# A change to a kernel

A Trainium2 kernel in Tile. Each change is traced through the code before it is run; then its result is given, and at the end why.

## The inputs

From the reference program:

~~~python
kernel_name = 'mk_seq_preln_d2_jaxref_r8_1abd85'
~~~

The reference program's inputs, by name, type and shape:

~~~text
L0_attn_z: float32 [2, 1024, 128]
L0_attn_wq: float32 [128, 64]
L0_attn_wk: float32 [128, 64]
L0_attn_wv: float32 [128, 64]
L0_attn_fcq_w: float32 [64, 1024]
L0_attn_fcq_b: float32 [1024]
L0_attn_fck_w: float32 [64, 1024]
L0_attn_fck_b: float32 [1024]
L0_attn_fcv_w: float32 [64, 1024]
L0_attn_fcv_b: float32 [1024]
L0_attn_fco_w: float32 [1024, 128]
L0_attn_fco_b: float32 [128]
L0_ffn_router_w: float32 [8, 128]
L0_ffn_up_proj: float32 [8, 128, 256]
L0_ffn_down_proj: float32 [8, 128, 128]
L1_attn_W_kv_down: float32 [128, 128]
L1_attn_W_k_up: float32 [128, 128]
L1_attn_W_v_up: float32 [128, 128]
L1_attn_W_q: float32 [128, 128]
L1_attn_W_q_rope: float32 [128, 32]
L1_attn_W_k_rope: float32 [128, 32]
L1_attn_W_o: float32 [128, 128]
L1_ffn_Wr1: float32 [128, 32]
L1_ffn_br1: float32 [32]
L1_ffn_Wr2: float32 [32, 8]
L1_ffn_br2: float32 [8]
L1_ffn_Ws1: float32 [128, 512]
L1_ffn_bs1: float32 [512]
L1_ffn_Ws2: float32 [512, 128]
L1_ffn_bs2: float32 [128]
L1_ffn_We1: float32 [8, 128, 512]
L1_ffn_be1: float32 [8, 512]
L1_ffn_We2: float32 [8, 512, 128]
L1_ffn_be2: float32 [8, 128]
~~~

## The kernel

This version passes the check below. Parts that the changes do not touch are left out, as marked.

~~~python
# ... lines 1 to 5 stand in the diff
from concourse.bass_types import dram_disjoint_views
from concourse._compat import with_exitstack
from concourse.masks import make_identity
F32 = mybir.dt.float32
I32 = mybir.dt.int32
U32 = mybir.dt.uint32
AF = mybir.ActivationFunctionType
ALU = mybir.AluOpType
AX = mybir.AxisListType
ET = mybir.EngineType
P = 128
C = 128
NB = 2
T = 1024
NT = T // P
QB = 512
NQB = T // QB
TPB = QB // P
# ... lines 24 to 26 left out
H1, D1, DR = 16, 8, 32
NE = 8
NI = 4
def sorted_tiles(nt):
    return (2 * nt * 128 - NE) // 128 + NE
NS = sorted_tiles(NT)
def bc(ap, shape):
    return ap.to_broadcast(list(shape))
@with_exitstack
def two_layers(ctx, tc, a, out):
    nc = tc.nc
    const = ctx.enter_context(tc.tile_pool(name="const", bufs=1))
    psum = {}
    def enter_psum(stack, ns, nt, na):
        for k, bufs in (("s", ns), ("t", nt), ("a", na)):
            psum[k] = stack.enter_context(tc.tile_pool(name=f"ps{k}", bufs=bufs, space=bass.MemoryType.PSUM))
    small = ctx.enter_context(tc.tile_pool(name="small", bufs=4))
    def wide():
        return psum["s"].tile([P, 2 * QB], F32, tag="s", name="ps_s")
    def bank():
        return psum["t"].tile([P, QB], F32, tag="t", name="ps_t")
    def acc_bank():
        return psum["a"].tile([P, QB], F32, tag="a", name="ps_a")
# ... lines 50 to 54 left out
    xs = []
    for b in range(NB):
# ... lines 57 to 60 left out
        xs.append(xb)
    ident = const.tile([P, P], F32, tag="ident", name="ident")
    make_identity(nc, ident)
# ... lines 64 to 70 left out
    f0w = late0.enter_context(tc.tile_pool(name="f0w", bufs=1, side="right"))
    enter_psum(ctx, 2, 3, 1)
    def root(r, v, gap=1):
        n = r.shape[1]
        w, z = [small.tile([P, NT], F32, tag=f"rt{k}", name=f"rt{k}", bufs=1)[:, :n] for k in range(2)]
        nc.vector.tensor_scalar(w, v, EPS, None, ALU.add)
        nc.gpsimd.tensor_tensor(r, w, bc(neg_half, [P, n]), ALU.pow)
        for _ in range(gap):
            yield
        nc.vector.tensor_tensor(z, r, r, ALU.mult)
        nc.vector.tensor_tensor(z, z, w, ALU.mult)
        nc.vector.tensor_scalar(z, z, -0.5, 1.5, ALU.mult, ALU.add)
        nc.vector.tensor_tensor(r, r, z, ALU.mult)
    def shift(mv, rstd):
        nm = small.tile([P, NT], F32, tag="shift", name="shift", bufs=2)[:, :rstd.shape[1]]
        nc.vector.scalar_tensor_tensor(nm, mv[:, :, 0], -1.0, rstd, ALU.mult, ALU.mult)
        return nm
    def layernorm_steps(b, pool, got, bufs=2, tag="lnT", first=False, gap=1):
        xb = xs[b]
        stats = small.tile([P, NT, 6], F32, tag="bnst", name="bnst", bufs=2)
        mv = small.tile([P, NT, 2], F32, tag="bnmv", name="bnmv", bufs=2)
        for t in range(NT):
            nc.vector.bn_stats(stats[:, t, :], xb[:, t, :])
            nc.vector.bn_aggr(mv[:, t, :], stats[:, t, :])
            if t % 2 == 1:
                yield
        rstd = small.tile([P, NT], F32, tag="rstd", name="rstd", bufs=2)
        if first:
            nc.scalar.activation(rstd, mv[:, :, 1], AF.Sqrt, bias=eps_col)
            nc.vector.reciprocal(rstd, rstd)
        else:
            yield from root(rstd, mv[:, :, 1], gap)
            nm = shift(mv, rstd)
# ... lines 104 to 123 left out
    def picks(lg, nt, softmax_of_top, hots, gates):
# ... lines 125 to 130 left out
        mx, ssum, rs = t2("r_mx"), t2("r_sum"), t2("r_rs")
        nc.vector.tensor_reduce(mx[:, :, 0], lg, AX.X, ALU.max)
        nc.vector.tensor_tensor(lg, lg, bc(mx, shape), ALU.subtract)
# ... lines 134 to 136 left out
        nc.vector.tensor_reduce(ssum[:, :, 0], pr, AX.X, ALU.add)
        nc.vector.reciprocal(rs, ssum)
        nc.vector.tensor_tensor(pr, pr, bc(rs, shape), ALU.mult)
        def pick(values, tag, hot):
            m, r = t2(f"r_m{tag}"), t2(f"r_k{tag}")
            eq = t3("r_eq")
            nc.vector.tensor_reduce(m[:, :, 0], values, AX.X, ALU.max)
            nc.vector.tensor_tensor(eq, values, bc(m, shape), ALU.is_equal)
            nc.vector.tensor_tensor(eq, eq, rank, ALU.mult)
            nc.vector.tensor_reduce(r[:, :, 0], eq, AX.X, ALU.max)
            nc.vector.tensor_tensor(hot, eq, bc(r, shape), ALU.is_equal)
# ... lines 148 to 150 left out
        rest = t3("r_rest")
        nc.vector.scalar_tensor_tensor(rest, hots[0], -2.0, pr, ALU.mult, ALU.add)
        m2 = pick(rest, "2", hots[1])
# ... lines 154 to 156 left out
        if softmax_of_top:
            nc.vector.tensor_tensor(den, m2, m1, ALU.subtract)
            nc.scalar.activation(g2, den, AF.Exp, scale=0.5)
            nc.vector.tensor_scalar(den, g2, 1.0, None, ALU.add)
            nc.vector.reciprocal(g1, den)
            nc.vector.tensor_tensor(g2, g2, g1, ALU.mult)
        else:
            nc.vector.tensor_tensor(den, m1, m2, ALU.add)
            nc.vector.reciprocal(den, den)
            nc.vector.tensor_tensor(g1, m1, den, ALU.mult)
            nc.vector.tensor_tensor(g2, m2, den, ALU.mult)
    def gates0(b, got):
        ps = bank()
# ... lines 170 to 176 left out
        yield from picks(lg, NT, False, [hot1, hot2], [g1, g2])
        shape = [P, NT, NE]
        gate = small.tile(shape, F32, tag="gate0", name="gate0", bufs=NB)
        nc.vector.tensor_tensor(hot1, hot1, bc(g1, shape), ALU.mult)
        nc.vector.tensor_tensor(gate, hot2, bc(g2, shape), ALU.mult)
        nc.vector.tensor_tensor(gate, gate, hot1, ALU.add)
        got.append(gate)
    def route0(b, pool, tag, bufs, got, gap):
        yield from layernorm_steps(b, pool, got, bufs, tag, gap=gap)
        yield
        yield from gates0(b, got)
    def experts0(b, got, temp):
        units = [(n, e) for n in range(NQB) for e in range(NE)]
        begun = []
        def step(begin=True):
            lnT, gate = got
            fresh = int(begin and len(units) > 0)
            if fresh:
                n, e = units.pop(0)
                s = wide()
                for k in range(2):
                    nc.tensor.matmul(s[:, k * QB:(k + 1) * QB], up0[:, e, k * P:(k + 1) * P],
                                     lnT[:, n * QB:(n + 1) * QB], start=True, stop=True)
                h = temp[0]()
                nc.scalar.activation(h, s[:, :QB], AF.Silu)
                nc.vector.tensor_tensor(h, h, s[:, QB:], ALU.mult)
                begun.append((n, e, h))
            if len(begun) > fresh:
                n, e, h = begun.pop(0)
                ps = bank()
# ... lines 207 to 210 left out
                nc.vector.tensor_tensor(o, ps.rearrange("p (t c) -> p t c", c=C),
                                        bc(gate[:, n * TPB:(n + 1) * TPB, e:e + 1], [P, TPB, C]), ALU.mult)
                xv = xs[b][:, n * TPB:(n + 1) * TPB, :]
                nc.gpsimd.tensor_tensor(xv, xv, o, ALU.add)
            return len(units) + len(begun)
        return step
    def places(hots, got):
        nt = hots.shape[2]
        ns = sorted_tiles(nt)
        shape = [P, nt, NE]
        hot = small.tile([P, NT, NE], F32, tag="s_hot", name="s_hot", bufs=1)[:, :nt, :]
        nc.vector.tensor_tensor(hot, hots[:, 0], hots[:, 1], ALU.add)
        below = f1.tile([P, QB], F32, tag="r1", name="below")[:, :P]
        nc.vector.tensor_scalar(below, upper, 0.0, None, ALU.is_lt)
        yield
# ... lines 226 to 241 stand in the diff
        upto = small.tile([P, 1, NE], F32, tag="s_up", name="s_up", bufs=1)
        nc.vector.tensor_tensor(wide_e, bc(count, square), bc(steps128[:, :, :NE], square), ALU.is_gt)
        nc.vector.tensor_reduce(tiles, wide_e, AX.X, ALU.add)
        nc.vector.tensor_tensor(wide_e, bc(tiles.unsqueeze(1), square), before, ALU.mult)
        nc.vector.tensor_reduce(upto[:, 0, :], wide_e, AX.X, ALU.add)
        base = small.tile([P, 1, NE], F32, tag="s_bs", name="s_bs", bufs=1)
        nc.vector.tensor_tensor(base[:, 0, :], upto[:, 0, :], tiles, ALU.subtract)
        nc.vector.scalar_tensor_tensor(pos, bc(base, shape), float(P), pos, ALU.mult, ALU.add)
        yield
        rows = small.tile([P, 2 * NT], F32, tag="s_rw", name="s_rw", bufs=1)[:, :2 * nt].rearrange("p (k t) -> p k t", k=2)
        for k in range(2):
            nc.vector.tensor_tensor(hots[:, k], hots[:, k], pos, ALU.mult)
            nc.vector.tensor_reduce(rows[:, k], hots[:, k], AX.X, ALU.add)
        ge = small.tile([1, NS, NE], F32, tag="s_ge", name="s_ge", bufs=1)[:, :ns, :]
        ef = small.tile([1, NS], F32, tag="s_ef", name="s_ef", bufs=1)[:, :ns]
        ei = small.tile([1, NS], I32, tag="s_ei", name="s_ei", bufs=2)[:, :ns]
        nc.vector.tensor_tensor(ge, bc(nth[:, :ns].unsqueeze(2), [1, ns, NE]), bc(upto[:1], [1, ns, NE]), ALU.is_ge)
        nc.vector.tensor_reduce(ef, ge, AX.X, ALU.add)
        nc.vector.tensor_scalar(ei, ef, float(NE - 1), None, ALU.min)
        got += [rows, ei]
    def tokens_of(rows, gates, got):
        nt = rows.shape[2]
        ns = sorted_tiles(nt)
        n = 2 * nt
        rows = rows.rearrange("p k t -> p (k t)")
        ge = f1.tile([P, QB], F32, tag="r1", name="ge")[:, :n * (ns + 1)].rearrange("p (n s) -> p n s", n=n)
        nc.vector.tensor_tensor(ge, bc(rows.unsqueeze(2), [P, n, ns + 1]),
                                bc(steps128[:, :, :ns + 1], [P, n, ns + 1]), ALU.is_ge)
        low = small.tile([P, 2 * NT], F32, tag="s_lo", name="s_lo", bufs=1)[:, :n]
        nc.vector.tensor_reduce(low, ge[:, :, 1:], AX.X, ALU.add)
        nc.vector.scalar_tensor_tensor(low, low, -float(P), rows, ALU.mult, ALU.add)
        yield
        tile_hot = a1.tile([P, 2 * QB], F32, tag="hs", name="hot")[:, :2 * n * ns].rearrange("p (n o s) -> p n o s", n=n, o=2)
        nc.vector.tensor_tensor(tile_hot[:, :, 0, :], ge[:, :, :ns], ge[:, :, 1:], ALU.subtract)
        shape = [P, nt, ns]
        for k in range(2):
            th = tile_hot[:, k * nt:(k + 1) * nt]
            nc.vector.tensor_tensor(th[:, :, 1, :], th[:, :, 0, :], bc(gates[:, k].unsqueeze(2), shape), ALU.mult)
            nc.vector.tensor_tensor(th[:, :, 0, :], th[:, :, 0, :], bc(number[:, k, :nt].unsqueeze(2), shape), ALU.mult)
        yield
        place_hot = f1.tile([P, 2 * NT, P], F32, tag="place_hot", name="place_hot")
        for c in range(0, n, TPB):
            w = min(TPB, n - c)
            nc.vector.tensor_tensor(place_hot[:, c:c + w, :], bc(place.unsqueeze(1), [P, w, P]),
                                    bc(low[:, c:c + w].unsqueeze(2), [P, w, P]), ALU.is_equal)
# ... lines 287 to 294 stand in the diff
        idx = small.tile([P, NS], F32, tag="s_ix", name="s_ix", bufs=2)[:, :ns]
        nc.vector.scalar_tensor_tensor(idx, row, 0.0, nobody[:, :ns], ALU.is_equal, ALU.mult)
        to = small.tile([P, NS], U32, tag="s_to", name="s_to", bufs=NB)[:, :ns]
        nc.vector.scalar_tensor_tensor(to, row, -1.0, idx, ALU.add, ALU.add)
        idx = small.tile([P, NS], F32, tag="s_ix", name="s_ix", bufs=2)[:, :ns]
        nc.vector.tensor_scalar(idx, row, float(T), -float(T), ALU.is_gt, ALU.mult)
        nc.vector.scalar_tensor_tensor(idx, row, -1.0, idx, ALU.add, ALU.add)
        token = small.tile([P, NS], U32, tag="s_id", name="s_id", bufs=NB)[:, :ns]
        nc.vector.tensor_scalar(token, idx, 0.0, None, ALU.max)
        got += [token, to, gate]
    routed0 = {0: [], 1: []}
    with ExitStack() as st:
        w0 = st.enter_context(tc.tile_pool(name="w0", bufs=1))
        a0 = st.enter_context(tc.tile_pool(name="a0", bufs=1))
        dr = st.enter_context(tc.tile_pool(name="dr0", bufs=2, space=bass.MemoryType.DRAM))
        NP = H0 // 2
# ... lines 311 to 316 left out
        bias = {}
        for k in "qkv":
            bias[k] = load(w0, f"b{k}", [P, NP], a[f"fc{k}"][D0:D0 + 1, :].rearrange("o (j p) -> p (o j)", p=P),
# ... lines 320 to 323 left out
        before = const.tile([P, NE, NE], F32, tag="before", name="before")
# ... lines 325 to 329 left out
        nc.vector.tensor_tensor(before, bc(rank3[:, :1, :], [P, NE, NE]), rank3.rearrange("p e r -> p r e"), ALU.is_ge)
# ... lines 331 to 333 left out
        def latents(b):
            got = []
            yield from layernorm_steps(b, a0, got, first=(b == 0))
# ... lines 337 to 340 left out
            for n in range(NQB):
                yield
                cols = slice(n * QB, (n + 1) * QB)
                ps = bank()
# ... lines 345 to 347 left out
            ps = bank()
            for t in range(NT):
                nc.tensor.matmul(ps[:, t * D0:(t + 1) * D0], lnT[:, t * P:(t + 1) * P], wv, start=True, stop=True)
            nc.scalar.copy(zv.rearrange("p t d -> p (t d)"), ps)
        def output_weights():
            fcvT = w0.tile([P, NP, D0], F32, tag="fcvT", name="fcvT")
            ps = bank()
            for j in range(NP):
                nc.tensor.transpose(ps[:, j * D0:(j + 1) * D0], fcv[:, j * P:(j + 1) * P], ident[:D0, :D0])
            nc.vector.tensor_copy(fcvT.rearrange("p j d -> p (j d)"), ps)
            for n in range(2):
                yield
                ps = bank()
# ... lines 361 to 366 left out
                nc.scalar.copy(wout[:, n * NP // 2:(n + 1) * NP // 2, :], ps.rearrange("p (j c) -> p j c", c=C))
        def output_bias():
            ps = bank()
            for j in range(NP):
                nc.tensor.matmul(ps[:1, :C], bias["v"][:, j:j + 1], fco[:, j, :],
                                 start=(j == 0), stop=(j == NP - 1))
            row = w0.tile([1, C], F32, tag="obrow", name="obrow")
            nc.vector.tensor_tensor(row, ps[:1, :C], fco_b, ALU.add)
            ps = bank()
            nc.tensor.matmul(ps[:, :C], ones_row, row, start=True, stop=True)
            full = w0.tile([P, C], F32, tag="obias", name="obias")
            nc.vector.tensor_copy(full, ps[:, :C])
            return full
        pairs = {}
        def project_qk(b, pr, n):
# ... lines 382 to 385 left out
            z, cols = lat[b][0], slice(n * QB, (n + 1) * QB)
            got = []
            for h in range(2):
                ps = bank()
# ... lines 390 to 392 left out
            nc.vector.tensor_scalar(qk[:, 0, cols], got[0], bias["q"][:, pr:pr + 1], 1.0 / math.sqrt(D0),
                                    ALU.add, ALU.mult)
            nc.scalar.activation(qk[:, 1, cols], got[1], AF.Identity, bias=bias["k"][:, pr:pr + 1])
        units = [(b, pr, qt) for b in range(NB) for pr in range(NP) for qt in range(NT)]
        N = len(units)
        probs, probsT, sums, recips, accs, aoTs = {}, {}, {}, {}, {}, {}
# ... lines 399 to 412 left out
        def exponentials(i, s, nmx):
            b, pr, qt = units[i]
            if qt == 0:
                sums[b, pr] = small.tile([P, 2, NT], F32, tag="ssum0", name="ssum0", bufs=3)
# ... lines 417 to 422 left out
        def reciprocals(key):
            rs = small.tile([P, 2, NT], F32, tag="rs0", name="rs0", bufs=2)
            nc.vector.reciprocal(rs, sums.pop(key))
            return rs
        def scale(key, rs):
# ... lines 428 to 433 left out
            flat = dr.tile([2, T], F32, tag="flat", name="flat")
# ... lines 435 to 439 left out
        def fill(i, f):
            h, half = f // 2, f % 2
# ... lines 442 to 446 left out
        def evict(i, f, ps, copy):
            h, half = f // 2, f % 2
            copy(probsT[i][h][:, half * TPB:(half + 1) * TPB, :], ps.rearrange("p (j q) -> p j q", q=P))
        def values(i):
            b, pr, qt = units[i]
            key = b, pr, qt // TPB
# ... lines 453 to 475 left out
        with tc.manual_schedule(engines={ET.PE, ET.DVE, ET.Activation}):
# ... lines 477 to 483 left out
            routing = route0(0, f0w, "lnT", 1, routed0[0], 1)
            temp = [lambda: a0.tile([P, T], F32, tag="pT", name="h0", bufs=6)[:, :QB],
                    lambda: a0.tile([P, T], F32, tag="p", name="o0", bufs=4)[:, :QB]]
            experts = experts0(0, routed0[0], temp)
            for i in range(N + 3):
# ... lines 489 to 504 left out
                if done:
                    rs = reciprocals(done)
# ... lines 507 to 516 left out
                after = (b, pr + 1) if pr + 1 < NP else (b + 1, 0)
# ... lines 518 to 554 left out
    for o in range(2):
        rows, rot = slice(o * 64, o * 64 + 32), slice(o * 64 + 32, o * 64 + 64)
# ... lines 557 to 565 left out
    a1 = ctx.enter_context(tc.tile_pool(name="a1", bufs=1))
# ... lines 567 to 569 left out
    def prepare(b):
        got = []
        yield from layernorm_steps(b, a1, got, 1, gap=1 if b else 5)
# ... lines 573 to 581 left out
        def rotated(k, src, scale, keep, bufs):
            w = wqk1[k].rearrange("c m o d -> c m (o d)")
            keep[b] = o = [a1.tile([P, T], F32, tag=f"{k}{g}", name=f"{k}{g}", bufs=bufs) for g in range(2)]
            for n in range(NQB):
                cols = slice(n * QB, (n + 1) * QB)
                rot = a1.tile([P, QB], F32, tag="rot", name="rot", bufs=2)
                for m, dst, table in ((2, rot, sinT), (0, o[0][:, cols], cosT), (1, o[1][:, cols], cosT)):
                    yield
                    ps = bank()
                    nc.tensor.matmul(ps, w[:, m, :], src[:, cols], start=True, stop=True)
                    nc.vector.scalar_tensor_tensor(dst, ps, scale, table[:, cols], ALU.mult, ALU.mult)
                    if m < 2:
                        nc.gpsimd.tensor_tensor(o[m][:, cols], o[m][:, cols], rot, ALU.add)
        def queries():
            yield from rotated("q", lnT, 1.0 / math.sqrt(D1 + DR), qTs, 1)
        if b == 0:
            yield from queries()
        yield from latents()
        yield from rotated("k", ckvs[b], 1.0, kTs, 2)
        if b:
            yield from queries()
    def mask_queries(b, qt):
        qm = a1.tile([P, 8, P], F32, tag="qm", name="qm", bufs=2)
        for g in range(2):
            nc.gpsimd.tensor_tensor(qm[:, g * 4:(g + 1) * 4, :],
                                    bc(qTs[b][g][:, qt * P:(qt + 1) * P].unsqueeze(1), [P, 4, P]),
                                    bc(hmask.unsqueeze(2), [P, 4, P]), ALU.mult)
        qms[b, qt] = qm
    def spread_values(b):
        for n in range(NQB):
            ps = bank()
# ... lines 613 to 616 left out
            for h in range(4):
                nc.vector.tensor_copy(vx[:, n * TPB:(n + 1) * TPB, :, h * 32:h * 32 + D1],
                                      ps.rearrange("p (t g h d) -> p t g h d", t=TPB, g=4, d=D1)[:, :, :, h, :])
    with tc.manual_schedule(engines={ET.PE, ET.DVE, ET.Activation, ET.Pool}):
        temp[:] = [lambda: a1.tile([P, 2 * T], F32, tag="pT", name="h0", bufs=2)[:, :QB],
                   lambda: a1.tile([P, 2 * T], F32, tag="p", name="o0", bufs=2)[:, :QB]]
        routing = route0(1, a1, "k0", 2, routed0[1], 5)
        while experts():
            for _ in range(2):
                next(routing, None)
        for _ in routing:
# ... lines 628 to 630 left out
        experts = experts0(1, routed0[1], temp)
        experts()
        while experts():
            for _ in range(2):
                left += next(steps, 1) is None
        for _ in steps:
# ... lines 637 to 640 left out
    w2 = ctx.enter_context(tc.tile_pool(name="w2", bufs=1, side="right"))
# ... lines 642 to 644 left out
    bs1 = load(w2, "bs1", [P, NI], a["bs1"], nc.gpsimd)
    be1 = load(w2, "be1", [P, NE * NI], a["be1"].rearrange("p e i -> p (e i)"), nc.gpsimd)
    bs1h = w2.tile([P, NI], F32, tag="bs1h", name="bs1h")
    nc.gpsimd.tensor_scalar(bs1h, bs1, 0.5, None, ALU.mult)
    be2 = load(w2, "be2", [P, NE * C], bc(a["be2"].rearrange("(o e) c -> o (e c)", o=1), [P, NE * C]), nc.gpsimd)
    bs2 = load(w2, "bs2", [P, C], bc(a["bs2"].rearrange("c o -> o c"), [P, C]), nc.gpsimd)
    ws1 = load(w2, "ws1", [C, NI * P], a["ws1"], nc.gpsimd)
    ws2 = load(w2, "ws2", [P, NI, C], a["ws2"].rearrange("(i p) c -> p i c", p=P), nc.gpsimd)
    we1 = load(w2, "we1", [C, NE * NI * P], a["we1"].rearrange("e c d -> c e d"), nc.gpsimd)
    we2 = load(w2, "we2", [P, NE * NI * C], a["we2"].rearrange("e (i p) c -> p (e i) c", p=P), nc.gpsimd)
    f1 = ctx.enter_context(tc.tile_pool(name="f1", bufs=1, side="right"))
    dr1 = ctx.enter_context(tc.tile_pool(name="dr1", bufs=1, space=bass.MemoryType.DRAM))
    normed, results, views = [], [], []
    for b in range(NB):
        normed.append(dr1.tile([T, C], F32, tag="normed", name="normed", bufs=NB))
        results.append(nc.dram_tensor(f"results{b}", (2 * T + NS * P, C), F32).ap())
        views.append(dram_disjoint_views(results[b], NS))
    upper = load(w2, "upper", [P, P], a["c_causal"], nc.gpsimd)
    ones = w2.tile([P, P], F32, tag="ones", name="ones")
    nc.gpsimd.memset(ones, 1.0)
# ... lines 665 to 671 left out
    def route1(b, t0, nt, tag_y, tag_n):
        if t0 == 0:
            y = a1.tile([P, T], F32, tag=tag_y, name="y1", bufs=1 if tag_y == "ckv" else 2)
            ys[b] = y.rearrange("p (t c) -> p t c", c=C)
            norms[b] = a1.tile([C, T], F32, tag=tag_n, name="lnT1", bufs=1 if tag_n == "lnT" else 2)
            gains[b] = small.tile([P, 2, NT], F32, tag="s_g", name="s_g", bufs=NB)
            hots[b] = small.tile([P, 2, NT, NE], F32, tag="s_h", name="s_h", bufs=NB)
        y, lnT = ys[b], norms[b]
        tiles = slice(t0, t0 + nt)
        cols = slice(t0 * P, (t0 + nt) * P)
        n = nt * P
        mv = small.tile([P, NT, 2], F32, tag="bnmv", name="bnmv", bufs=2)
        stats = small.tile([P, NT, 6], F32, tag="bnst", name="bnst", bufs=2)
        for t in range(t0, t0 + nt):
            nc.vector.bn_stats(stats[:, t, :], xs[b][:, t, :])
# ... lines 687 to 693 stand in the diff
                                 scale=rstd[:, q:q + 1])
        yield
        ps = bank()
        for q in range(nt):
            t = t0 + q
            nc.tensor.transpose(ps[:, q * P:(q + 1) * P], y[:, t, :], ident)
        nc.scalar.copy(lnT[:, cols], ps[:, :n])
        if nt > 1:
            nc.sync.dma_start(out=normed[b][t0 * P:(t0 + nt) * P, :].rearrange("(t p) c -> p t c", p=P),
                              in_=y[:, tiles, :])
        nc.gpsimd.tensor_tensor(xs[b][:, tiles, :], xs[b][:, tiles, :], bc(bs2.unsqueeze(1), [P, nt, C]), ALU.add)
        yield
        r1 = f1.tile([P, QB], F32, tag="r1", name="r1")
        nc.vector.memset(r1[32:33, :n], 1.0)
        ps = bank()
        nc.tensor.matmul(ps[:32, :n], wr1, lnT[:, cols], start=True, stop=True)
        nc.vector.tensor_scalar(r1[:32, :n], ps[:32, :n], br1, 0.0, ALU.add, ALU.max)
        yield
        ps = bank()
        for q in range(nt):
            nc.tensor.matmul(ps[:, q * NE:(q + 1) * NE], r1[:33, q * P:(q + 1) * P], wr2, start=True, stop=True)
        logits = small.tile([P, NT, NE], F32, tag="r_lg", name="r_lg", bufs=1)[:, :nt, :]
        nc.vector.tensor_copy(logits, ps[:, :nt * NE].rearrange("p (t e) -> p t e", e=NE))
        yield from picks(logits, nt, True, [hots[b][:, k, tiles, :] for k in range(2)],
                         [gains[b][:, k, tiles].unsqueeze(2) for k in range(2)])
        yield
    def send1(b, nt):
        got = []
        yield from places(hots[b][:, :, :nt], got)
        rows, tiles_of[b] = got
        yield
        got = []
# ... lines 726 to 740 stand in the diff
        def fetch(s0):
            got[s0] = f1.tile([P, TPB, C], F32, tag="back", name="back", bufs=2)
            for s in range(s0, min(s0 + TPB, ns)):
                nc.gpsimd.indirect_dma_start(
                    out=got[s0][:, s - s0, :], out_offset=None, in_=normed[b][:nt * P, :],
                    in_offset=bass.IndirectOffsetOnAxis(ap=token[:, s:s + 1], axis=0))
        def turn(s0):
            n = min(TPB, ns - s0)
            _, v = nc.values_load_multi_w_load_instructions(
                tiles_of[b][:, s0:s0 + n], engines={ET.PE, ET.DVE}, min_val=0, max_val=NE - 1,
                skip_runtime_bounds_check_because="a count that is limited to NE - 1")
            vals.update(zip(range(s0, s0 + n), v))
            ps = bank()
            for q in range(n):
                nc.tensor.transpose(ps[:, q * P:(q + 1) * P], got[s0][:, q, :], ident)
            xT[s0] = f1.tile([C, TPB * P], F32, tag="xT1", name="xT1", bufs=2)
            nc.scalar.copy(xT[s0][:, :n * P], ps[:, :n * P])
            if s0 and s0 + TPB < ns:
# ... lines 759 to 819 stand in the diff
        nc.sync.dma_start(out=out[b, rows, :].rearrange("(t p) c -> p t c", p=P), in_=xs[b][:, t0:t0 + nt, :])
    def combine1(b, nt):
        z = a1.tile([P, 2, NT, C], F32, tag="pT", name="z", bufs=2)
        groups = [(t0, min(TPB, nt - t0)) for t0 in range(0, nt, TPB)]
        for t0, n in groups:
            for k in range(2):
                rows = k * T + t0 * P
                nc.sync.dma_start(out=z[:, k, t0:t0 + n], in_=results[b][rows:rows + n * P, :].rearrange("(t p) c -> p t c", p=P))
        for _ in range(4):
            yield
        for t0, n in groups:
            yield
            xv = xs[b][:, t0:t0 + n, :]
            for k in range(2):
                nc.vector.tensor_tensor(xv, z[:, k, t0:t0 + n], xv, ALU.add)
            store(b, t0, n)
# ... lines 836 to 852 stand in the diff
                    nc.tensor.matmul(ps[:, q * C:(q + 1) * C], hs[:, i, q * P:(q + 1) * P], ws2[:, 2 * i2 + i, :],
                                     start=(i == 0), stop=(i == 1))
            nc.vector.scalar_tensor_tensor(xv, ps, 0.5, xv, ALU.mult, ALU.add)
            yield
    with ExitStack():
        units = [(b, qt, pr) for b in range(NB) for qt in range(NT) for pr in range(8)]
        N = len(units)
        probs, probsT, sums, recips, accs, outs = {}, {}, {}, {}, {}, {}
        def short(i):
            return i < N and units[i][1] < TPB
        def scores(i):
            b, qt, pr = units[i]
            nk = (qt + 1) * P
            if short(i):
                both = wide()
                s = [both[:, h * QB:(h + 1) * QB] for h in range(2)]
            else:
                s = [wide(), wide()]
            for n in range((nk + QB - 1) // QB):
                w = min(QB, nk - n * QB)
                for h in range(2):
                    rows = slice(h * 64, h * 64 + 64)
                    nc.tensor.matmul(s[h][:, n * QB:n * QB + w], qms[b, qt][rows, pr, :],
                                     kTs[b][pr // 4][rows, n * QB:n * QB + w], start=True, stop=True)
            return s
        def maximum(i, s, to):
            nk = (units[i][1] + 1) * P
            nmx = small.tile([P, 1], F32, tag="nmx", name="nmx", bufs=4)
            nc.vector.tensor_tensor_reduce(to[:, :nk], s[:, :nk], cmask[:, T - nk:], -1.0, 3e38,
                                           ALU.add, ALU.min, nmx)
            return nmx
        def maxima(i, s):
            if short(i):
                return s, [maximum(i, s[h], s[h]) for h in range(2)]
            p = a1.tile([P, 2, T], F32, tag="p", name="p", bufs=2)
            return [p[:, h, :] for h in range(2)], [maximum(i, s[h], p[:, h, :]) for h in range(2)], p
        def exponentials(i, s, nmx, p=None):
            b, qt, pr = units[i]
            nk = (qt + 1) * P
            if pr == 0:
                sums[b, qt] = small.tile([P, H1], F32, tag="ssum1", name="ssum1", bufs=2)
            if p is None:
                p = a1.tile([P, 2, T], F32, tag="p", name="p", bufs=2)
            probs[i] = p
            for h in range(2):
                head = pr // 4 * 8 + h * 4 + pr % 4
                nc.scalar.activation(p[:, h, :nk], s[h][:, :nk], AF.Exp, bias=nmx[h], scale=-1.0,
                                     accum_out=sums[b, qt][:, head:head + 1])
        def blocks(i):
            return [(h, j) for h in range(2) for j in range(units[i][1] + 1)]
        def fill(i, f):
            ps = bank()
            for c, (h, j) in enumerate(blocks(i)[4 * f:4 * f + 4]):
                nc.tensor.transpose(ps[:, c * P:(c + 1) * P], probs[i][:, h, j * P:(j + 1) * P], ident)
            return ps
        def evict(i, f, ps, copy):
# ... lines 909 to 925 stand in the diff
        def values(i):
            b, qt, pr = units[i]
            if pr == 0:
                accs[b, qt] = acc_bank()
            acc = accs[b, qt]
            for j in range(qt + 1):
                for h in range(2):
                    g = pr // 4 * 2 + h
                    k = j % 2
                    to = (g + 2 * k) % 4
                    nc.tensor.matmul(acc[to * 32:(to + 1) * 32, k * P:(k + 1) * P],
# ... lines 937 to 939 left out
            if pr == 7:
                n = min(2, qt + 1) * P
                aoT = small.tile([H1 * D1, 2 * P], F32, tag="ao1", name="ao1", bufs=1)
                nc.vector.tensor_tensor(aoT[:, :n], acc[:, :n], recips.pop((b, qt))[:, :n], ALU.mult)
                outs[b, qt] = aoT
        def project_out(b, qt):
            ps = bank()
            aoT = outs.pop((b, qt))
            for k in range(min(2, qt + 1)):
                nc.tensor.matmul(ps[:, :C], aoT[:, k * P:(k + 1) * P], wo1[:, k, :], start=(k == 0),
                                 stop=(k == min(1, qt)))
            xv = xs[b][:, qt, :]
# ... lines 952 to 967 stand in the diff
            for i in range(N + 3):
                ends = units[i - 1][:2] if 1 <= i <= N and units[i - 1][2] == 7 else None
                ahead = short(i) and short(i + 1)
                if i < N and i not in issued:
                    if ahead:
                        issue(i)
                    else:
# ... lines 975 to 980 stand in the diff
                    probsT[i - 1] = a1.tile([P, 2 * NT, P], F32, tag="pT", name="pT", bufs=2)
                    for f in range(nf):
                        ps.append(fill(i - 1, f))
                        if f == 0 and not short(i - 1):
                            evict(i - 1, 0, ps[0], nc.scalar.copy)
                if i < N:
                    if i in issued:
# ... lines 988 to 995 stand in the diff
                        turn = nf == 1 and i % 2 == 0
                        evict(i - 1, 0, ps[0], nc.scalar.copy if turn else nc.vector.tensor_copy)
                        if nf > 1:
                            evict(i - 1, 1, ps[1], nc.scalar.copy)
# ... lines 1000 to 1015 stand in the diff
                    b, qt, pr = units[i]
                    if b == 0 and qt >= 2 and (i % 2 or qt >= NT - 2) and (left > 6 or (qt, pr) >= (NT - 2, 3)):
                        next(steps, None)
                        left -= 1
                    if (b, qt, pr) == (0, NT - 1, 4):
                        for _ in steps:
                            pass
                    if qt + 1 < NT and pr == 0:
                        mask_queries(b, qt + 1)
                    elif b + 1 < NB and (qt, pr) == (NT - 1, 5):
# ... lines 1026 to 1043 stand in the diff
                pass
            store(1, NT - 1, 1)
def _arrays(i):
    import numpy as np
    def row(v):
        return np.asarray(v).reshape(1, -1)
    def rotary(w):
        w = np.asarray(w)
        return [w, w[:, DR // 2:], w[:, :DR // 2]]
    def heads_and_rotary(w, r):
# ... lines 1054 to 1057 left out
    f1 = {k: np.asarray(i[f"L1_ffn_{k}"]) for k in
          ("Wr1", "br1", "Wr2", "br2", "Ws1", "bs1", "Ws2", "bs2", "We1", "be1", "We2", "be2")}
    a = {
# ... lines 1061 to 1067 left out
        "wr1": f1["Wr1"], "br1": f1["br1"].reshape(-1, 1),
        "wr2": np.concatenate([f1["Wr2"], row(f1["br2"])], 0),
        "ws1": f1["Ws1"], "bs1": f1["bs1"].reshape(NI, P).T, "ws2": f1["Ws2"], "bs2": f1["bs2"].reshape(-1, 1),
        "we1": f1["We1"], "be1": f1["be1"].reshape(NE, NI, P).transpose(2, 0, 1),
        "we2": f1["We2"], "be2": f1["be2"],
# ... lines 1073 to 1081 left out
    for h in range(8):
        hmask[h * D1:(h + 1) * D1, h] = 1.0
    hmask[64:] = 1.0
    a["c_hmask"] = hmask
    a["c_causal"] = np.triu(np.full((P, P), NEG, f), 1)
    a["c_rank"] = np.broadcast_to(np.arange(NE, 0, -1).astype(f), (P, NT, NE))
    return {k: np.ascontiguousarray(v) for k, v in a.items()}
def kernel(**inputs):
    import concourse.bacc as bacc
    from concourse.bass_utils import run_bass_kernel_spmd
# ... lines 1092 to 1100 left out
~~~

## The check

Each version is built for the chip and then run in the instruction-level simulator with its race detector on. The run must end, and the outputs must be finite and agree with the reference within bounds. A version can fail by a data race, a semaphore race, a deadlock, NaN or inf, wrong values, a read of memory that it has not written, or a refusal by the build. The simulator fills memory that was never written with NaN and refuses most reads of bytes that still belong to an earlier tile. Tile gives a tile its slot at its first write; tiles of one tag take their slots in the order in which the code first writes them, while other ready work may be reordered; a deadlock over slots is found when the kernel is built. The race detector takes semaphore waits and drains, with what follows from them, as order. Queue order serves between TensorE's matmuls and transposes, except in the row-tile case below; on another engine it does not order a compute instruction's write after an earlier compute instruction's read, whatever the distance. It also counts as data races, when nothing orders them, two engines on one PSUM bank and 32-partition quadrant, reads included; two matmuls from different row tiles of one tiling mode into one bank and quadrant; and two Pool instructions in which different Q7 cores both read or both write the same 16 partitions, the cores being counted from each operand's start partition. A wait on an engine's compute instruction covers its earlier compute instructions. Most reads of SBUF or PSUM bytes last written under another tensor's name are refused, padding included.

## Change 1, to the kernel above

~~~diff
--- before.py
+++ after.py
@@ -1,5 +1,6 @@
 import math
 from contextlib import ExitStack
+from itertools import chain
 import concourse.bass as bass
 import concourse.tile as tile
 from concourse import mybir
@@ -226,16 +227,16 @@
         flat = hot.rearrange("p t e -> p (t e)")
         n = nt * NE
         ps = bank()
-        nc.tensor.matmul(ps[:, :n], below, flat, start=True, stop=False)
-        for d in range(1, nt):
-            nc.tensor.matmul(ps[:, d * NE:n], ones, flat[:, :n - d * NE], start=False, stop=(d == nt - 1))
-        total = bank()
-        nc.tensor.matmul(total[:, :n], ones, flat, start=True, stop=True)
-        count = small.tile([P, NE, 1], F32, tag="s_cnt", name="s_cnt", bufs=1)
-        nc.vector.tensor_reduce(count[:, :, 0], total[:, :n].rearrange("p (t e) -> p e t", e=NE), AX.X, ALU.add)
-        pos = small.tile([P, NT, NE], F32, tag="s_pos", name="s_pos", bufs=1)[:, :nt, :]
-        nc.vector.tensor_copy(pos, ps[:, :n].rearrange("p (t e) -> p t e", e=NE))
-        yield
+        nc.tensor.matmul(ps[:, :n], below, flat, start=True, stop=True)
+        nc.tensor.matmul(ps[:, n:2 * n], ones, flat, start=True, stop=True)
+        both = small.tile([P, 2, NT, NE], F32, tag="s_pos", name="s_pos", bufs=1)[:, :, :nt, :]
+        nc.vector.tensor_copy(both, ps[:, :2 * n].rearrange("p (k t e) -> p k t e", k=2, e=NE))
+        pos, upto_tile = both[:, 0], both[:, 1]
+        for t in range(1, nt):
+            nc.vector.tensor_tensor(upto_tile[:, t, :], upto_tile[:, t, :], upto_tile[:, t - 1, :], ALU.add)
+        yield
+        nc.vector.tensor_tensor(pos[:, 1:, :], pos[:, 1:, :], upto_tile[:, :nt - 1, :], ALU.add)
+        count = upto_tile[:, nt - 1, :].unsqueeze(2)
         square = [P, NE, NE]
         wide_e = small.tile(square, F32, tag="s_sq", name="s_sq", bufs=1)
         tiles = small.tile([P, NE], F32, tag="s_tl", name="s_tl", bufs=1)
@@ -287,8 +288,13 @@
             yield
         at = bank()
         for c in range(n):
-            nc.tensor.matmul(at[:, :2 * ns], place_hot[:, c, :], tile_hot[:, c].rearrange("p o s -> p (o s)"),
+            nc.tensor.matmul(at[:2 * ns, :P], tile_hot[:, c].rearrange("p o s -> p (o s)"), place_hot[:, c, :],
                              start=(c == 0), stop=(c == n - 1))
+        atT = f1.tile([P, QB], F32, tag="r1", name="atT")[:2 * ns, :P]
+        nc.scalar.copy(atT, at[:2 * ns, :P])
+        yield
+        at = bank()
+        nc.tensor.transpose(at[:, :2 * ns], atT, ident[:2 * ns, :2 * ns])
         gate = small.tile([P, NS], F32, tag="s_gt", name="s_gt", bufs=NB)[:, :ns]
         nc.scalar.copy(gate, at[:, ns:2 * ns])
         row = at[:, :ns]
@@ -687,7 +693,7 @@
             nc.vector.bn_aggr(mv[:, t, :], stats[:, t, :])
         yield
         rstd = small.tile([P, NT], F32, tag="rstd", name="rstd", bufs=2)[:, tiles]
-        yield from root(rstd, mv[:, tiles, 1])
+        yield from root(rstd, mv[:, tiles, 1], 6 if nt == 1 else 1)
         nm = shift(mv[:, tiles], rstd)
         for q in range(nt):
             nc.scalar.activation(y[:, t0 + q, :], xs[b][:, t0 + q, :], AF.Identity, bias=nm[:, q:q + 1],
@@ -726,15 +732,17 @@
         yield from tokens_of(rows, gains[b][:, :, :nt], got)
         rows_of[b] = got
         yield
-    def hidden1(ps, bias):
+    def biased1(ps, bias):
         h = f1.tile([P, NI * P], F32, tag="h1", name="h1", bufs=3)
         nc.vector.tensor_tensor(h.rearrange("p (f t) -> p f t", f=NI), ps.rearrange("p (f t) -> p f t", f=NI),
                                 bc(bias.unsqueeze(2), [P, NI, P]), ALU.add)
         th = f1.tile([P, NI * P], F32, tag="th1", name="th1", bufs=1)
         nc.scalar.activation(th, h, AF.Tanh, scale=0.5)
+        return h, th
+    def hidden1(h, th):
         nc.vector.scalar_tensor_tensor(h, th, 1.0, h, ALU.add, ALU.mult)
         return h
-    def experts1(b, nt):
+    def experts1(b, nt, lead):
         got, xT, vals, u, h = {}, {}, {}, {}, {}
         token, to, gate = rows_of[b]
         ns = token.shape[1]
@@ -759,61 +767,70 @@
                 fetch(s0 + TPB)
         fetch(0)
         fetch(TPB)
-        yield
-        yield
+        for _ in range(lead):
+            yield
         turn(0)
-        for i in range(ns + 3):
+        o = {}
+        for i in range(ns + 4):
             yield
+            if i >= 4:
+                j = i - 4
+                nc.scalar.mul(o[j], o[j], gate[:, j:j + 1])
+                nc.gpsimd.indirect_dma_start(
+                    out=views[b][j], out_offset=bass.IndirectOffsetOnAxis(ap=to[:, j:j + 1], axis=0),
+                    in_=o.pop(j), in_offset=None)
+            if 2 <= i <= ns + 1:
+                h[i - 2] = hidden1(*h[i - 2])
             if i < ns:
                 ps = bank()
                 nc.tensor.matmul(ps, xT[i // TPB * TPB][:, i % TPB * P:(i % TPB + 1) * P],
                                  we1[:, bass.ds(vals[i] * (NI * P), NI * P)], start=True, stop=True)
                 u[i] = f1.tile([P, NI * P], F32, tag="u1", name="u1", bufs=2)
                 nc.scalar.copy(u[i], ps)
-                if i % TPB == TPB - 1 and i + 1 < ns:
-                    turn(i + 1)
             if 1 <= i <= ns:
                 ps = bank()
                 for f in range(NI):
                     nc.tensor.transpose(ps[:, f * P:(f + 1) * P], u[i - 1][:, f * P:(f + 1) * P], ident)
-                h[i - 1] = hidden1(ps, be1[:, bass.ds(vals[i - 1] * NI, NI)])
-            if i >= 3:
+                h[i - 1] = biased1(ps, be1[:, bass.ds(vals[i - 1] * NI, NI)])
+            if 3 <= i <= ns + 2:
                 j = i - 3
                 ps = bank()
                 for f in range(NI):
                     nc.tensor.matmul(ps[:, :C], h[j][:, f * P:(f + 1) * P],
                                      we2[:, bass.ds((vals[j] * NI + f) * C, C)],
                                      start=(f == 0), stop=(f == NI - 1))
-                o = f1.tile([P, C], F32, tag="o1", name="o1", bufs=4)
-                nc.vector.scalar_tensor_tensor(o, ps[:, :C], 0.5, be2[:, bass.ds(vals[j] * C, C)],
+                o[j] = f1.tile([P, C], F32, tag="o1", name="o1", bufs=4)
+                nc.vector.scalar_tensor_tensor(o[j], ps[:, :C], 0.5, be2[:, bass.ds(vals[j] * C, C)],
                                                ALU.mult, ALU.add)
-                nc.scalar.mul(o, o, gate[:, j:j + 1])
-                nc.gpsimd.indirect_dma_start(
-                    out=views[b][j], out_offset=bass.IndirectOffsetOnAxis(ap=to[:, j:j + 1], axis=0),
-                    in_=o, in_offset=None)
+            if i % TPB == TPB - 1 and i + 1 < ns:
+                turn(i + 1)
     def all_experts1(b, t):
         gate = small.tile([P, 2, NE], F32, tag="gate1", name="gate1", bufs=1)
         for k in range(2):
             nc.vector.tensor_tensor(gate[:, k, :], hots[b][:, k, t, :], bc(gains[b][:, k, t:t + 1], [P, NE]), ALU.mult)
         nc.vector.tensor_tensor(gate[:, 0, :], gate[:, 0, :], gate[:, 1, :], ALU.add)
-        h = {}
-        for i in range(NE + 2):
+        h, o = {}, {}
+        for i in range(NE + 3):
+            if i >= 3:
+                nc.scalar.mul(o[i - 3], o[i - 3], gate[:, 0, i - 3:i - 2])
+                nc.gpsimd.tensor_tensor(xs[b][:, t, :], xs[b][:, t, :], o.pop(i - 3), ALU.add)
+            if 1 <= i <= NE:
+                h[i - 1] = hidden1(*h[i - 1])
             if i < NE:
                 ps = bank()
                 for f in range(NI):
                     c = (i * NI + f) * P
                     nc.tensor.matmul(ps[:, f * P:(f + 1) * P], we1[:, c:c + P], norms[b][:, t * P:(t + 1) * P],
                                      start=True, stop=True)
-                h[i] = hidden1(ps, be1[:, i * NI:(i + 1) * NI])
-            if i >= 2:
+                h[i] = biased1(ps, be1[:, i * NI:(i + 1) * NI])
+            if 2 <= i <= NE + 1:
                 e = i - 2
                 ps = bank()
                 for f in range(NI):
                     nc.tensor.matmul(ps[:, :C], h[e][:, f * P:(f + 1) * P], we2[:, (e * NI + f) * C:(e * NI + f + 1) * C],
                                      start=(f == 0), stop=(f == NI - 1))
-                o = f1.tile([P, C], F32, tag="o1", name="o1", bufs=4)
-                nc.vector.scalar_tensor_tensor(o, ps[:, :C], 0.5, be2[:, e * C:(e + 1) * C], ALU.mult, ALU.add)
-                nc.vector.scalar_tensor_tensor(xs[b][:, t, :], o, gate[:, 0, e:e + 1], xs[b][:, t, :], ALU.mult, ALU.add)
+                o[e] = f1.tile([P, C], F32, tag="o1", name="o1", bufs=4)
+                nc.vector.scalar_tensor_tensor(o[e], ps[:, :C], 0.5, be2[:, e * C:(e + 1) * C], ALU.mult, ALU.add)
             yield
     def store(b, t0, nt):
         rows = slice(t0 * P, (t0 + nt) * P)
@@ -836,17 +853,25 @@
     def shared1(b, n):
         cols = slice(n * QB, (n + 1) * QB)
         xv = xs[b][:, n * TPB:(n + 1) * TPB, :].rearrange("p t c -> p (t c)")
+        begun = None
+        def end():
+            h, th = begun
+            nc.vector.scalar_tensor_tensor(h, th, 1.0, h, ALU.add, ALU.mult)
         for i2 in range(NI // 2):
             hs = a1.tile([P, 2 * QB], F32, tag="hs", name="hs").rearrange("p (i n) -> p i n", i=2)
             for i in (0, 1):
+                if i:
+                    end()
                 f = 2 * i2 + i
                 x, h = bank(), hs[:, i, :]
                 nc.tensor.matmul(x, ws1[:, f * P:(f + 1) * P], norms[b][:, cols], start=True, stop=True)
                 nc.scalar.activation(h, x, AF.Identity, bias=bs1[:, f:f + 1])
-                th = f1.tile([P, NI * P], F32, tag="th1", name="th1", bufs=1)
+                th = a1.tile([P, QB], F32, tag="rot", name="ths", bufs=2)
                 nc.scalar.activation(th, x, AF.Tanh, bias=bs1h[:, f:f + 1], scale=0.5)
-                nc.vector.scalar_tensor_tensor(h, th, 1.0, h, ALU.add, ALU.mult)
+                begun = h, th
                 yield
+            end()
+            yield
             ps = bank()
             for q in range(TPB):
                 for i in (0, 1):
@@ -909,17 +934,15 @@
             n = min(4, len(blocks(i)) - 4 * f)
             copy(probsT[i][:, 4 * f:4 * f + n, :], ps[:, :n * P].rearrange("p (j q) -> p j q", q=P))
         def reciprocals(key):
-            rs = small.tile([P, H1], F32, tag="rs1", name="rs1", bufs=2)
-            nc.vector.reciprocal(rs, sums.pop(key))
             full = small.tile([P, H1 + H1 // 2, D1], F32, tag="rsw1", name="rsw1", bufs=1)
-            nc.vector.tensor_copy(full[:, :H1, :], bc(rs.unsqueeze(2), [P, H1, D1]))
-            nc.vector.tensor_copy(full[:, H1:, :], full[:, :H1 // 2, :])
-            return full
+            total = sums.pop(key)
+            nc.vector.reciprocal(full[:, :H1, :], bc(total.unsqueeze(2), [P, H1, D1]))
+            nc.vector.reciprocal(full[:, H1:, :], bc(total[:, :H1 // 2].unsqueeze(2), [P, H1 // 2, D1]))
+            return full.rearrange("p h d -> p (h d)")
         def spread(key, full):
             ps = bank()
-            flat = full.rearrange("p h d -> p (h d)")
             for k in range(2):
-                nc.tensor.matmul(ps[:, k * P:(k + 1) * P], flat[:, k * 64:k * 64 + P], ident, start=True, stop=True)
+                nc.tensor.matmul(ps[:, k * P:(k + 1) * P], full[:, k * 64:k * 64 + P], ident, start=True, stop=True)
             r = small.tile([P, 2 * P], F32, tag="recip1", name="recip1", bufs=1)
             nc.scalar.copy(r, ps[:, :2 * P])
             recips[key] = r
@@ -952,16 +975,16 @@
             nc.vector.tensor_tensor(xv, ps[:, :C], xv, ALU.add)
         with tc.manual_schedule(engines={ET.PE, ET.DVE, ET.Activation, ET.Pool}):
             steps = prepare(1)
-            experts = experts1(0, NT)
+            experts = experts1(0, NT, 1)
             last = N // 2 + 8 * (NT - 1) + 3
             side = [(N // 2 + 3, route1(0, 0, TPB, "ckv", "lnT")), (0, route1(0, TPB, TPB, "ckv", "lnT")),
                     (0, send1(0, NT)), (0, shared1(0, 0)), (0, shared1(0, 1)),
-                    (N // 2 + 8 * TPB + 3, route1(1, 0, TPB, "k0", "k1")), (0, shared1(1, 0)),
+                    (N // 2 + 8 * TPB + 3, route1(1, 0, TPB, "k0", "k1")),
                     (last, route1(1, TPB, 3, "k0", "k1")), (0, send1(1, NT - 1))]
             def work(i):
                 while side and i >= side[0][0] and next(side[0][1], N) is not None:
                     side.pop(0)
-            issued = {}
+            issued, ended = {}, None
             def issue(i):
                 s = scores(i)
                 issued[i] = maxima(i, s)
@@ -975,6 +998,9 @@
                         s = scores(i)
                 if ahead:
                     issue(i + 1)
+                if ended:
+                    spread(*ended)
+                ended = None
                 ps = []
                 if 1 <= i <= N:
                     nf = (len(blocks(i - 1)) + 3) // 4
@@ -988,8 +1014,6 @@
                         exponentials(i, *issued.pop(i))
                     else:
                         exponentials(i, *maxima(i, s))
-                if ends:
-                    full = reciprocals(ends)
                 if ps:
                     del probs[i - 1]
                     if short(i - 1):
@@ -1000,16 +1024,17 @@
                     else:
                         for f in range(1, nf):
                             evict(i - 1, f, ps[f], nc.scalar.copy if f == 3 else nc.vector.tensor_copy)
+                if ends:
+                    ended = ends, reciprocals(ends)
+                if i >= last:
+                    work(i)
                 if 2 <= i <= N + 1:
                     values(i - 2)
                     if units[i - 2] == (0, NT - 1, 7):
                         spread_values(1)
-                if ends:
-                    spread(ends, full)
                 if i >= 3 and units[i - 3][2] == 7:
                     project_out(*units[i - 3][:2])
-                for _ in range(2 if i >= last else 1):
-                    work(i)
+                work(i)
                 if i >= N // 2 + 8 * TPB and i % 2:
                     next(experts, None)
                 if i < N:
@@ -1026,18 +1051,23 @@
                         mask_queries(b + 1, 0)
             def run(*steps):
                 return any([next(g, N) is None for g in steps])
-            shared, routing = shared1(1, 1), route1(1, NT - 1, 1, "k0", "k1")
+            half, rest = shared1(1, 0), chain(route1(1, NT - 1, 1, "k0", "k1"), shared1(1, 1))
             while side:
                 work(N)
-                run(experts) or run(routing)
-            after = experts1(1, NT - 1)
+                run(experts) or run(half)
+            lead = 4
+            after = experts1(1, NT - 1, lead)
+            run(after)
+            for _ in range(lead):
+                run(rest)
+                run(experts) or run(half)
             while run(experts):
                 run(after)
-                run(routing)
             combining = combine1(0, NT)
             while run(after):
-                run(routing, combining) or run(shared)
-            while run(routing, shared):
+                run(half) or run(rest)
+                run(combining)
+            while run(half) or run(rest):
                 pass
             dense, combining = all_experts1(1, NT - 1), combine1(1, NT - 1)
             while run(combining, dense):
~~~

### Trace

1. Hunks in order.
 - `chain` is imported.
 - `places`: counts go through one bank, `both` (tag `s_pos`) replaces `pos`, and `s_cnt` goes.
 - `tokens_of`: the gather matmul has its operands swapped, and `atT` (tag `r1`), a yield and a transpose are added.
 - `route1`: gap 6 for one tile.
 - `hidden1` is split into `biased1`/`hidden1`, so `h1` and `th1` live longer.
 - `experts1`: `lead`, `ns + 4` trips, `turn` moved last, `o` kept in a dict.
 - `all_experts1`: one more trip, and the sum into `xs` moves to Pool.
 - `shared1`: `ths` on tag `rot`, with a deferred `end()`.
 - `reciprocals` writes `rsw1` directly, and `spread` moves to the next iteration.
 - `work` calls are moved, and the tail loops are reordered.

2. `places`, nt = 8: n = 64, and the two matmuls fill columns 0..63 and 64..127. Does the second `start=True` harm the first? It clears bits over the bank, not data (the Trainium skill's PSUM page), and neither group accumulates afterwards. The running sum makes `upto_tile[t]` the total over tiles 0..t. `pos[:, 1:]` adds `upto_tile[:, :nt-1]`, which is the old sum over earlier tiles. `count` is [P, 8, 1], as the broadcast needs. For nt = 7 the `both` view has three free dimensions, and all of it is written by the copy. Values agree.

3. `tokens_of`: ns = 2040 // 128 + 8 = 23, so 2*ns = 46 (nt = 7: 21 and 42). The stationary operand is `tile_hot[:, c]` at [128, 46] and the moving one is `place_hot[:, c, :]` at [128, 128], so the output is `at[:46, :128]`, exactly the transpose of the old result. The transpose with `ident[:46, :46]` restores [128, 46]. ScalarE may read PSUM, and only written partitions are read.

4. Does `atT` collide on `r1`? The earlier holder `ge` is last read by `tile_hot`'s subtract, emitted before `atT`'s first write. Other `r1` users are `below` and `route1`. Side generators run one after another, and the remaining `route1(1, NT - 1, ...)` starts only after `while side`. No interleaved holder is printed.

5. The added yield delays `rows_of`. Is it set when `experts1` first reads it at i = 97? Work starts at i = 67, one call per i, giving 31 calls by 97. An exhausted generator passes straight to the next one. `route1` yields 6 + p times, p being those in `picks` on left-out lines. `send1` yields 3 + 1 + 1 + 1 + 4 + 1 + 1 = 12, and `rows_of` is set in its twelfth call. The need is 2(6 + p) + 12 <= 31, so p <= 3. The left-out gaps in `picks` offer about three places; p itself cannot be read.

6. `experts1` slots. At trip i, `hidden1` finishes h[i-2], `biased1` allocates h[i-1], and the matmul reads h[i-3]. Three are live with `bufs=3`. `th1` from trip i is read at the top of trip i + 1, before the next write, so one slot serves. `o[j]` is made at trip j + 3 and scaled and sent at j + 4; four slots suffice. The last trip is i = 26, j = 22, where `o[22]` exists from trip 25. `turn(i + 1)` at the end of trip 3 gives `xT[4]` and `vals[4..7]` before trip 4.

7. Can the two `experts1` generators overlap on `th1` and `h1`? `experts` has 28 yields and gets 17 calls in the main loop (odd i, 97..129). With p = 3 the late side items start at i = 123 and get 16 calls: 9 go to `route1` and 7 to `send1`. Five yields remain, so `while side` runs six times. `experts` then has 5 left, and the lead loop uses 4. The loop `while run(experts): run(after)` makes one trip, leaving `after` at its second lead yield. With p = 2 it makes two trips and `after` stands at its third. `turn(0)` needs a fifth call, so no `h1` overlap arises.

8. `after` starts with `fetch(0)` and `fetch(TPB)` on tag `back`, 2 slots. Call k of `experts` runs trip k - 3. With p = 3, 23 calls are past, so trip 20 is done and `turn(20)`, at trip 19, has consumed the last `back`. With p = 2 it is call 22, trip 19, still just done. Free slots follow.

9. Tag `hs`: `tile_hot` in `send1(1)` lives over yields, and `half` also takes `hs`. In `while side`, `half` runs only once `experts` is exhausted; by step 7 it is not. In the lead loop `rest` takes at most four steps, all in `route1`, so its `shared1(1, 1)` does not meet `half`; later `run(half) or run(rest)` finishes `half` first.

10. `shared1`: `begun` is a cell read by `end()`. h0 is finished at the top of i = 1, and h1 before the output matmuls. `rot` has two slots and the same [P, QB] shape; `prepare(1)` is drained by (0, NT-1, 4), before the first `shared1`. `norms[1]` columns for tile 7 are written by `route1` ahead of `shared1(1, 1)` in the chain.

11. `spread` timing: for an end unit e, `reciprocals` runs at i = e + 1, `spread` at the start of e + 2, and `recips.pop` in `values(e)` later in e + 2. For e = 127: 128, 129, 129. `sums` is complete, since `exponentials(e)` ran at trip e. Both reciprocals fill all 24*8 = 192 columns of `full`, and the slice with k = 1 ends at 192. `spread`'s bank is copied at once; `fill` then needs up to 4 banks with the first evicted early, leaving three. No slot cycle follows.

12. The early `work(i)` at i >= 123 reads `xs[1]` tiles 4..6. Unit (1, 6, 7) is index 119, projected at i = 122. The data is ready.

13. `all_experts1`: 11 trips. `o[i-3]` exists for i = 3..10 and h holds three. Pool reads SBUF only (`xs`, `o1`), on all 128 partitions from 0, so each core keeps its own slice; the crossings with ScalarE and DVE get semaphores.

14. Space: `s_pos` gains 256 bytes, while `s_cnt` (32) and `rs1` (2*64) go. Net +96 bytes; the total cannot be formed.

15. Weighing: no certain fault stands. The riskiest new coupling is the schedule count, `rows_of` at i = 97 and `h1`/`hs` in the tail. In the tail it is closed by `lead = 4` and `run(experts) or run(half)` for the likely p, and for `rows_of` at i = 97 by the count of step 5. A pass is the forecast; a larger unseen p or a lost slot order would be the way to fail.

Verdict before the run: it passes the check (chance of passing: 79 in 100).

### Result

The version passed the check. It also gave the right result on a Trainium2 chip.

## Why change 1 passed

A near version read memory that it had not written, or went out of bounds:

~~~text
RuntimeError: Attempt to read data for sbuf tensor lnT1_13744 (id: 1748) accessed memory that's potentially conflicting with
  - k1_8920 (line 589, id: 1067)
~~~

From that version to this one:

~~~diff
--- before.py
+++ after.py
@@ -1,4 +1,5 @@
 import math
 from contextlib import ExitStack
+from itertools import chain
 import concourse.bass as bass
 import concourse.tile as tile
@@ -979,5 +980,5 @@
             side = [(N // 2 + 3, route1(0, 0, TPB, "ckv", "lnT")), (0, route1(0, TPB, TPB, "ckv", "lnT")),
                     (0, send1(0, NT)), (0, shared1(0, 0)), (0, shared1(0, 1)),
-                    (N // 2 + 8 * TPB + 3, route1(1, 0, TPB, "k0", "k1")), (0, shared1(1, 0)),
+                    (N // 2 + 8 * TPB + 3, route1(1, 0, TPB, "k0", "k1")),
                     (last, route1(1, TPB, 3, "k0", "k1")), (0, send1(1, NT - 1))]
             def work(i):
@@ -1051,20 +1052,21 @@
             def run(*steps):
                 return any([next(g, N) is None for g in steps])
-            shared, routing = shared1(1, 1), route1(1, NT - 1, 1, "k0", "k1")
+            half, rest = shared1(1, 0), chain(route1(1, NT - 1, 1, "k0", "k1"), shared1(1, 1))
             while side:
                 work(N)
-                run(experts) or run(shared)
+                run(experts) or run(half)
             lead = 4
             after = experts1(1, NT - 1, lead)
             run(after)
             for _ in range(lead):
-                run(routing)
-                run(experts) or run(shared)
+                run(rest)
+                run(experts) or run(half)
             while run(experts):
                 run(after)
             combining = combine1(0, NT)
             while run(after):
-                run(shared) or run(routing, combining)
-            while run(routing, combining):
+                run(half) or run(rest)
+                run(combining)
+            while run(half) or run(rest):
                 pass
             dense, combining = all_experts1(1, NT - 1), combine1(1, NT - 1)
~~~

The riskiest place is `shared1(1, 1)`, which reads `norms[b][:, cols]` over columns 512 to 1023. Tile 7's columns, 896 to 1023, are written only by `route1(1, NT - 1, 1, "k0", "k1")`. With gap 6 its copy `nc.scalar.copy(lnT[:, cols], ps[:, :n])` comes in the ninth call. The passing version puts both into `rest` with `chain(...)`, so `shared1(1, 1)` is first entered after that `route1` has ended. What fills in meanwhile is `half`, `shared1(1, 0)`, which reads columns 0 to 511, written by an earlier item of `side`.

In the near version `shared1(1, 1)` was the filler. `routing` gets at most four calls before `while run(after)`, and that loop tries `run(shared)` first. So the matmul on `ws1` is issued before tile 7's columns are written, whatever the left-out yields. For b = 1 `lnT1` has tag `k1`, so those bytes still belonged to an old key tile, which is the named pair: `lnT1_13744` read, `k1_8920` underneath. The rule, that such a read is refused, is the checker's, shown by the message. Tile orders accesses as the code issues them and cannot wait for a write issued later. The near version on a chip: not run.

The trace in hindsight. The forecast was right. Step 10 decided it, in its last sentence: columns "for tile 7 are written by `route1` ahead of `shared1(1, 1)` in the chain". Step 15 ranked another place, the schedule counts, as riskiest. Recounted: 12 yields in `send1`, 28 in `experts`, 17 main-loop calls, 11 trips of `all_experts1`, +96 bytes. Steps 5, 7 and 8, and step 9 through step 7, rested on a guess at the left-out yields of `picks`. The pass settles that `rows_of` is set before the first `experts1` reads it, and that slots of `back`, `h1` and `hs` caused no failure here; it does not give the value of p.

To carry over. When generators that fill schedule gaps are reordered, check for each one which columns of a shared tile it reads and that the generator writing them has been advanced past that write, counting its calls including gap yields. Chaining reader after writer fixes the order regardless of the counts.
